# Gated cross-attention followed by a capacity-limited top-two expert feed-forward layer

A Trainium2 kernel in raw Bass, and a series of changes to it. Each change is traced through the code, then its result is given.

The kernel runs cross-attention for eight batches of 512 tokens and then sends each token through its chosen experts out of eight. Attention is a chain of `Body` schedules, `START`, `FIRST`, a `Fori` over `MIDDLE`, `LAST` and `END`; each of a batch's 32 steps treats one head and one block of 128 queries, with projection and routing jobs of this and the neighbouring batches placed beside it. Every job fills one place of the two-bank PSUM `ring`: the tensor engine raises `filled`; for "q", "k", "v", "o" and "x" the scalar engine copies a high part, and the vector engine subtracts it to form the low part and raises `drained` for the bank; the scalar engine alone drains "h", and the vector engine alone drains "l", "r" and "w". The expert phase works on chunks of 256 tokens, with SiLU on the scalar engine and the product and its low part on the vector engine. Each engine has its own instruction stream, and only counting semaphores, many with thresholds from `at(b, per_batch, n)`, order one against another.

## The inputs

The reference program's inputs, by name, type and shape:

~~~text
x: float32 [8, 512, 256]
ctx_1024: float32 [8, 1024, 256]
g_xattn: float32 [1]
g_ffn: float32 [1]
L0_xattn_Wq: float32 [256, 512]
L0_xattn_Wk: float32 [256, 512]
L0_xattn_Wv: float32 [256, 512]
L0_xattn_Wo: float32 [512, 256]
L0_xattn_bo: float32 [256]
L0_ffn_router_weight: float32 [8, 256]
L0_ffn_ff_pre_act_weight: float32 [8, 1024, 256]
L0_ffn_gate_weight: float32 [8, 1024, 256]
L0_ffn_ff_post_act_weight: float32 [8, 256, 1024]
~~~

## The kernel

This version passes the check below. Parts that the changes do not touch are left out, as marked.

~~~python
from contextlib import ExitStack
from copy import copy
import concourse.bass as bass
from concourse import mybir
from concourse.bass import ds
F32 = mybir.dt.float32
F32R = mybir.dt.float32r
BF16 = mybir.dt.bfloat16
I32 = mybir.dt.int32
U32 = mybir.dt.uint32
ALU = mybir.AluOpType
ACT = mybir.ActivationFunctionType
AX = mybir.AxisListType
P = 128
B, N, D = 8, 512, 256
M = 1024
H, DH = 8, 64
INNER = H * DH
T = B * N
KC = D // P
QT = N // P
KT = M // P
UNITS = H * QT
PAIRS = H // 2
SCALE = DH ** -0.5
LN_EPS = 1e-5
E = 8
GROUPS = P // E
GT = T // GROUPS
FF = 1024
FC = FF // P
EPS = 1.1920929e-07
CAPACITY = (T * 2 * 5 + 4 * E - 1) // (4 * E)
WEIGHT_BITS = 30
CHUNK = 256
ST = CHUNK // P
MOST_CHUNKS = 2 * T // CHUNK + 2 * E
PAD = 2 * CHUNK
ROWS = T + PAD
RW = D + 4
JOBS = {
    0: [("q", 1, 0)], 1: [("k", 1, 0)], 2: [("k", 1, 1)], 3: [("w", 1, 0)], 5: [("w", 1, 1)],
    6: [("v", 1, 0)], 7: [("v", 1, 1)], 8: [("q", 2, 0)], 9: [("h", 0, 0)], 10: [("k", 2, 0)],
    11: [("h", 1, 0)], 12: [("k", 2, 1)], 13: [("l", 0, 0)], 14: [("v", 1, 2)], 15: [("v", 1, 3)],
    16: [("q", 3, 0)], 17: [("k", 3, 0), ("r", 0, 0)], 18: [("k", 3, 1)], 19: [("w", 0, 0)],
    20: [("x", 0, 0)], 21: [("w", 0, 1)], 22: [("x", 1, 0)], 24: [("v", 0, 0)], 25: [("v", 0, 1)],
    26: [("v", 0, 2)], 27: [("q", 0, 0)], 28: [("v", 0, 3)], 29: [("k", 0, 0)], 30: [("k", 0, 1)],
}
GATE_STEPS = 23
RANK_STEPS = 5
CONSTS = 15
END_STEPS = 18
class Body:
    def __init__(self, b, prev, own, nxt, offset, before):
        self.b, self.prev, self.own, self.nxt, self.before = b, prev, own, nxt, before
        self.steps, place = [], offset
        for u in range(UNITS if own or nxt else END_STEPS):
            mine = []
            if u % 2 == 0 and (prev if u < 4 else own):
                mine.append(("o", ((u - 4) % UNITS) // 2, 0))
            for job in JOBS.get(u, []):
                if job[0] in "hlr" or job[:2] == ("w", 1):
                    wanted = prev
                elif job[0] in "xqkv" and u >= 20:
                    wanted = nxt
                else:
                    wanted = own
                if wanted:
                    mine.append(job)
            self.steps.append([(job, place + i) for i, job in enumerate(mine)])
            place += len(mine)
        self.end = place
        self.where = {job: c for step in self.steps for job, c in step}
    def of(self, b):
        body = copy(self)
        body.b = b
        return body
    def place(self, job):
        if job[0] != "x" and job[1] > 0:
            return self.where[job]
        return self.before.where[job] - RING
RING = Body(1, True, True, True, 0, None).end
START = Body(-1, False, False, True, RING, None)
FIRST = Body(0, False, True, True, START.end - RING, START)
MIDDLE = Body(1, True, True, True, FIRST.end - RING, None)
MIDDLE.before = MIDDLE
LAST = Body(B - 1, True, True, False, MIDDLE.end - RING, MIDDLE)
END = Body(B, True, False, False, LAST.end - RING, LAST)
assert RING % 2 == 0 and MIDDLE.end - RING == FIRST.end - RING
def at(b, per_batch, n):
    return b * per_batch + n
def until(eng, sem, value):
    if not isinstance(value, int) or value > 0:
        eng.wait_ge(sem, value)
def build(nc, x, ctx_t, g_attn, g_ffn, wq, wk, wv, wo, bo, rw_t, w1_t, wg_t, w2_t, out):
    lists = nc.dram_tensor("lists", (E * ROWS, RW), F32, kind="Internal").ap()
    weights_of = nc.dram_tensor("weights_of", (E * ROWS, 1), F32, kind="Internal").ap()
    with ExitStack() as ctx:
        def sem(name):
            return ctx.enter_context(nc.semaphore(name))
        def tile(where, name, shape, dt=F32):
            return where.enter_context(nc.sbuf_tensor(name, shape, dt))
# ... lines 103 to 158 left out
        attn.close()
        moe = ExitStack()
        w_raw = [tile(moe, f"{n}_raw", [P, KC * FF]) for n in ("w1", "wg", "w2")]
        w_h = [[tile(moe, f"{n}_h{i}", [P, KC * FF], F32R) for n in ("w1", "wg", "w2")]
               for i in range(2)]
        w_l = [[tile(moe, f"{n}_l{i}", [P, KC * FF], F32R) for n in ("w1", "wg", "w2")]
               for i in range(2)]
        e_rows = tile(moe, "e_rows", [P, ST, RW])
        et_h = tile(moe, "et_h", [P, KC, CHUNK], F32R)
        et_l = tile(moe, "et_l", [P, KC, CHUNK], F32R)
        silu = tile(moe, "silu", [P, CHUNK])
        act_f = tile(moe, "act_f", [P, 2, CHUNK])
        act_h = tile(moe, "act_h", [P, FC, CHUNK], F32R)
        act_l = tile(moe, "act_l", [P, FC, CHUNK], F32R)
        y = tile(moe, "y", [P, ST, D])
        pad_rows = tile(moe, "pad_rows", [P, PAD // P, RW])
        zeros = tile(moe, "zeros", [P, PAD // P, D])
        y_weight = tile(moe, "y_weight", [P, ST])
        next_token = tile(moe, "next_token", [P, ST])
        y_token = tile(moe, "y_token", [P, ST], U32)
        y_at = tile(moe, "y_at", [P, ST], U32)
        e_base = tile(moe, "e_base", [P, 1])
        by_expert = tile(moe, "by_expert", [P, GT])
        work = tile(moe, "work", [P, 5, GT])
        threshold = tile(moe, "threshold", [P, 1], I32)
        candidate = tile(moe, "candidate", [P, 1], I32)
        raised = tile(moe, "raised", [P, 1], I32)
# ... lines 186 to 192 left out
        scores = banks.enter_context(nc.psum_tensor("scores", [P, 2, M], F32))
        turned = banks.enter_context(nc.psum_tensor("turned", [P, 2, N], F32))
        ring = banks.enter_context(nc.psum_tensor("ring", [P, 2, 512], F32))
        banks.close()
        banks = ExitStack()
        ffn1 = banks.enter_context(nc.psum_tensor("ffn1", [P, 4, 2, CHUNK], F32))
        e_turned = banks.enter_context(nc.psum_tensor("e_turned", [P, KC, CHUNK], F32))
        ffn2 = banks.enter_context(nc.psum_tensor("ffn2", [P, ST, 512], F32))
        misc = banks.enter_context(nc.psum_tensor("misc", [P, 512], F32))
# ... lines 202 to 276 left out
        def alone(eng):
            eng.sem_inc(waited, 1)
        def wait_filled(eng, body, c):
            eng.wait_ge(filled, at(body.b, RING, c + 1))
        def wait_drained(eng, body, c):
            until(eng, drained[c % 2], at(body.b, RING // 2, c // 2 + 1))
        def wait_all_drained(eng, body, places):
            for bank in range(2):
                of_bank = [c for c in places if c % 2 == bank]
                if of_bank:
                    wait_drained(eng, body, max(of_bank))
        def batches(eng, run):
            run(START)
            run(FIRST)
            with eng.Fori(1, B - 1) as b:
                run(MIDDLE.of(b))
            run(LAST)
            run(END)
# ... lines 295 to 312 left out
        def _(sp):
# ... lines 314 to 346 left out
            def run(body):
                b = body.b
                if body is START:
                    start()
                    return
                if body.nxt:
                    sp.wait_ge(ctx_split, at(b, 2, 2))
                    alone(sp)
                    load_ctx(b + 1, 0)
                if body.prev:
                    wait_drained(sp, body, body.where[("w", 1, 1)])
                    alone(sp)
                    store_sum(b - 1)
                    sp.wait_ge(sum_stored, at(b, 16, 0))
                    alone(sp)
                    sp.wait_ge(normed[1], at(b, QT, 0))
                    alone(sp)
                else:
                    load_wo()
                if body.own:
                    load_x(b, x_sum, sum_loaded)
                if body.nxt:
                    if body.prev:
                        wait_filled(sp, body, body.where[("l", 0, 0)])
                        alone(sp)
                    else:
                        wait_filled(sp, body, body.place(("x", 1, 0)))
                        alone(sp)
                    load_x(b + 1, x_in, x_loaded)
                    sp.wait_ge(ctx_split, at(b, 2, 3))
                    alone(sp)
                    load_ctx(b + 1, 1)
                elif body.own:
                    wait_filled(sp, body, body.where[("k", 3, 1)])
                    alone(sp)
                    for i in range(3):
                        load_w(sp, i, 0, w_first[i])
# ... lines 384 to 424 left out
        def _(pool):
# ... lines 426 to 465 left out
            def split_ctx(b, half):
# ... lines 467 to 469 left out
                nc.gpsimd.tensor_scalar(ctx_h[:, :, part], ctx_raw[:, :, :], 1.0, 1.0,
                                        ALU.mult, ALU.mult).then_inc(ctx_hi, 1)
                pool.wait_ge(ctx_hi, at(b, 2, half + 1))
                nc.gpsimd.tensor_tensor(ctx_l[:, :, part], ctx_raw[:, :, :],
# ... lines 474 to 479 left out
            def normalise(which, b, src, dst):
                pool.wait_ge(ln_ready[which], at(b, 1, 1))
                alone(pool)
                for q in range(QT):
                    nc.gpsimd.tensor_scalar(dst[:, q, 0:D], src[:, q, :],
                                            norm[:, which, 4, q:q + 1], norm[:, which, 5, q:q + 1],
                                            ALU.mult, ALU.add).then_inc(normed[which], 1)
            def scatter(b, i):
                q, k = i // 2, i % 2
# ... lines 489 to 494 left out
            def run(body):
                b = body.b
                for u in range(len(body.steps)):
                    if body.own:
                        pool.wait_ge(rec_done, at(b, UNITS, u + 1))
                        alone(pool)
                        nc.gpsimd.tensor_scalar(probs[:, u % 2, :], probs[:, u % 2, :],
                                                row_rec[:, u % 2:u % 2 + 1], 1.0, ALU.mult, ALU.mult)\
                            .then_inc(scaled, 1)
                    if body.prev:
                        if u == 6:
                            power(1, b - 1)
                        if u == 7:
                            normalise(1, b - 1, x_sum, rows)
                        if UNITS - 10 <= u < UNITS - 2:
                            scatter(b - 1, u - (UNITS - 10))
                        if u == UNITS - 1:
                            pool.wait_ge(listed, at(b - 1, 16 * 2 * QT, 16 * 2 * QT))
                            alone(pool)
                    if body.own and u == 12:
                        pool.wait_ge(sum_loaded, at(b, 16, 16))
                        pool.wait_ge(bias_done, 1)
                        nc.gpsimd.tensor_tensor(
                            x_sum[:, :, :], x_sum[:, :, :],
                            bias_o[:, :].unsqueeze(1).to_broadcast([P, QT, D]), ALU.add)\
                            .then_inc(biased, 1)
                    if body.nxt:
                        if u == 16:
                            power(0, b + 1)
                        if u == 18:
                            normalise(0, b + 1, x_in, x_in)
                        if u == 20:
                            if body.own:
                                wait_filled(pool, body, body.where[("k", 3, 1)])
                            split_ctx(b + 1, 0)
                        if u == 22:
                            split_ctx(b + 1, 1)
                if body is END:
                    for i in range(2 * QT):
                        scatter(b - 1, i)
            batches(pool, run)
            def split_w(e, i, parity):
# ... lines 537 to 541 left out
                nc.gpsimd.tensor_scalar(w_h[parity][i][:, :], w_raw[i][:, :], 1.0, 1.0,
                                        ALU.mult, ALU.mult).then_inc(w_hi, 1)
                pool.wait_ge(w_hi, at(e, 3, i + 1))
                nc.gpsimd.tensor_tensor(w_l[parity][i][:, :], w_raw[i][:, :],
# ... lines 546 to 619 left out
        def _(pe):
# ... lines 621 to 623 left out
            def make_scores(body, u):
                b, h, q = body.b, u // QT, u % QT
                buf, ab = (h // 2) % 2, h % 2
                if u % (2 * QT) == 0:
                    wait_all_drained(pe, body, [body.place(("q", h // 2, 0))] +
                                     [body.place(("k", h // 2, keys)) for keys in range(2)])
                until(pe, exp_done, at(b, UNITS, u - 1))
# ... lines 631 to 638 left out
            def turn(body, n):
                pe.wait_ge(scaled, at(body.b, UNITS, n + 1))
                for j in range(2):
                    until(pe, pt_lo, at(body.b, 2 * UNITS, 2 * n - 1 + j))
                    for i in range(4):
                        kt = 4 * j + i
                        last = nc.tensor.transpose(turned[:, j, i * P:(i + 1) * P],
                                                   probs[:, n % 2, kt * P:(kt + 1) * P], ident[:, :])
                    last.then_inc(turned_done, 1)
            def wait_for_job(body, u, what):
                kind, i, j = what
                b = body.b
                reads = []
                if kind == "o":
                    m = i - 2 * H if u < 4 else i
                    pe.wait_ge(pt_lo, at(b, 2 * UNITS, 4 * m + 4))
                    if i % H == 0:
                        reads = [body.place(("v", i // H, keys)) for keys in range(4)]
                if kind == "w":
                    if body is FIRST and i == 0 and j == 0:
                        pe.wait_ge(weights_split, 5)
                    reads = [body.where[("o", H * i + H - 2 + j, 0)]]
                if kind == "x":
                    pe.wait_ge(normed[0], at(b + 1, QT, QT))
                if kind == "v" and i == 0 and j % 2 == 0:
                    pe.wait_ge(ctx_split, at(b + 1, 2, 1 + j // 2))
                    if body is START:
                        pe.wait_ge(weights_split, 3)
                if kind == "q" and i == 0:
                    reads = [body.where[("x", 0, 0)], body.where[("x", 1, 0)]]
                if kind == "h":
                    pe.wait_ge(normed[1], at(b - 1, QT, 2 * i + 2))
                if kind == "l":
                    reads = [body.where[("h", 0, 0)], body.where[("h", 1, 0)]]
                if kind == "r":
                    pe.wait_ge(chosen_done, at(b - 1, 1, 1))
                return reads
            def do_job(what, bank):
                kind, i, j = what
                if kind == "q":
                    cols = slice(i * P, (i + 1) * P)
                    for kc in range(KC):
                        last = passes(bank, (wq_h[:, kc, cols], wq_l[:, kc, cols]),
                                      (xt_h[:, kc, :], xt_l[:, kc, :]), kc == 0, kc == KC - 1)
                if kind == "k":
                    cols, keys = slice(i * P, (i + 1) * P), slice(j * 512, (j + 1) * 512)
                    for kc in range(KC):
                        last = passes(bank, (wk_h[:, kc, cols], wk_l[:, kc, cols]),
                                      (ctx_h[:, kc, keys], ctx_l[:, kc, keys]), kc == 0, kc == KC - 1)
                if kind == "v":
                    cols = slice(i * 256, (i + 1) * 256)
# ... lines 690 to 729 left out
                if kind == "o":
                    h, m = i // 2, i % 2
                    for kt in range(KT):
                        for part in (pt_h, pt_l):
                            last = nc.tensor.matmul(bank[:, 0:2 * P], v_hl[:, kt, h, :],
                                                    part[:, m, kt, :],
                                                    start=kt == 0 and part is pt_h,
                                                    stop=kt == KT - 1 and part is pt_l)
                last.then_inc(filled, 1)
            def run(body):
                for u, jobs in enumerate(body.steps):
                    if body.own:
                        make_scores(body, u)
                    if body.prev if u < 2 else body.own:
                        turn(body, u - 2)
                    for what, c in jobs:
                        reads = wait_for_job(body, u, what)
                        wait_all_drained(pe, body, reads + [c - 2])
                        do_job(what, ring[:, c % 2, :])
            pe.wait_ge(consts, CONSTS)
            pe.wait_ge(small_loaded, 64)
            batches(pe, run)
            pe.wait_ge(list_row_done, B)
            for half in range(2):
                last = nc.tensor.transpose(misc[:, half * P:(half + 1) * P],
                                           assigned[:, :, half::2], ident[:, :])
            last.then_inc(gathered, 1)
# ... lines 757 to 784 left out
            def down(g, c, parity):
                pe.wait_ge(act_lo, g * FC + c + 1)
                for st in range(ST):
                    if c == 0:
# ... lines 789 to 819 left out
        def _(act):
            act.sem_inc(y_done[0], 1)
            def hi(dst, src):
                return nc.scalar.activation(dst, src, ACT.Copy)
            def split_raw(i, raw, dst, loads):
                act.wait_ge(raw_loaded[i], 16 * loads)
                hi(dst, raw).then_inc(raw_hi, 1)
            def drain(body, u, what, c):
                kind, i, j = what
                if kind in "lrw":
                    return
                bank = ring[:, c % 2, :]
                wait_filled(act, body, c)
                if kind == "h":
                    hi(x_in[:, 2 * i:2 * i + 2, :].rearrange("p q d -> p (q d)"), bank)\
                        .then_inc(drained[c % 2], 1)
                    return
                if kind == "q":
                    for ab in range(2):
                        for half in range(2):
                            last = hi(q_h[half * DH:(half + 1) * DH, i % 2, ab, :],
                                      bank[ab * DH:(ab + 1) * DH, :])
                if kind == "k":
                    for ab in range(2):
                        head = slice(ab * DH, (ab + 1) * DH)
                        last = hi(k_st[head, i % 2, ab, j * 512:(j + 1) * 512], bank[head, :])
                if kind == "v":
                    last = hi(v_hl[:, 2 * j:2 * j + 2, 4 * i:4 * i + 4, 0:DH],
                              bank.rearrange("p (t h d) -> p t h d", t=2, d=DH))
                if kind == "o":
                    toks = slice((i % 2) * 2 * P, (i % 2 + 1) * 2 * P)
                    last = hi(ot_h[:, (i // 2) % 4, toks], bank[:, 0:2 * P])
                if kind == "x":
                    last = hi(xt_h[:, i, :], bank)
                last.then_inc(hi_done[kind], 1)
            def run(body):
                b = body.b
                for u, jobs in enumerate(body.steps):
                    if body is START and u == 19:
                        flat = x_sum[:, :, :].rearrange("p q d -> p (q d)")
                        for i, (dst, raw) in enumerate(((wq_h, probs[:, 0, :]), (wk_h, probs[:, 1, :]),
                                                        (wv_h, flat))):
                            split_raw(i, raw, dst[:, :, :].rearrange("p c n -> p (c n)"), 1)
                    if body is FIRST and u in (5, 8):
                        half = (u - 5) // 3
                        split_raw(3 + half, x_sum[:, :, :], wo_h[:, half * 4:half * 4 + 4, :], 2)
                    if body.prev if u < 2 else body.own:
                        n = u - 2
                        toks = slice((n % 2) * P, (n % 2 + 1) * P)
                        for j in range(2):
                            act.wait_ge(turned_done, at(b, 2 * UNITS, 2 * n + j + 1))
                            hi(pt_h[:, (n // 2) % 2, 4 * j:4 * j + 4, toks],
                               turned[:, j, :].rearrange("p (k t) -> p k t", t=P)).then_inc(pt_hi, 1)
                    if body.own:
                        act.wait_ge(neg_done, at(b, UNITS, u + 1))
                        nc.scalar.activation(probs[:, u % 2, :], scores[:, u % 2, :], ACT.Exp,
                                             bias=neg_max[:, u % 2:u % 2 + 1], scale=SCALE,
                                             accum_out=row_sum[:, u % 2:u % 2 + 1])\
                            .then_inc(exp_done, 1)
                    if body.prev and u == 14:
                        wait_drained(act, body, body.where[("l", 0, 0)])
                        nc.scalar.activation(gate[:, 1, :, :], gate[:, 0, :, :], ACT.Exp)\
                            .then_inc(gate_exp, 1)
                    for what, c in jobs:
                        drain(body, u, what, c)
            act.wait_ge(small_loaded, 64)
            nc.scalar.activation(tanh_g[:, :], tanh_g[:, :], ACT.Tanh).then_inc(tanh_done, 1)
            batches(act, run)
            def finish(n):
                act.wait_ge(weight_here, n * (16 * ST))
                act.wait_ge(ffn2_done, n * ST)
                act.wait_ge(added, n * (16 * ST))
                nc.scalar.activation(y[:, 0, :], ffn2[:, 0, 0:D], ACT.Copy,
                                     scale=y_weight[:, 0:1]).then_inc(y_done[0], 1)
            def chunk(g, follows):
                act.wait_ge(e_turned_done, g + 2)
                act.wait_ge(ffn1_done, g * FC + 1)
                hi(et_h[:, :, :], e_turned[:, :, :]).then_inc(et_hi, 1)
                for c in range(FC):
                    act.wait_ge(ffn1_done, g * FC + c + 2)
                    nc.scalar.activation(silu[:, :], ffn1[:, c % 4, 1, :], ACT.Silu)\
                        .then_inc(silu_done, 1)
                    act.wait_ge(act_done, g * FC + c + 5)
                    hi(act_h[:, c, :], act_f[:, c % 2, :]).then_inc(act_hi, 1)
                    if c == 0 and follows:
                        finish(g)
            act.wait_ge(table_done, 1)
            with act.Fori(0, E) as e:
                chunks = act.value_load(table[0:1, 0, ds(e, 1)], min_val=2, max_val=T // CHUNK)
                before = act.value_load(table[0:1, 1, ds(e, 1)], min_val=0, max_val=MOST_CHUNKS)
                chunk(act.snap(before + 0), False)
                with act.Fori(1, chunks) as j:
                    chunk(act.snap(before + j), True)
                finish(act.snap(before + chunks))
        @block.vector
        def _(v):
            v.sem_inc(y_done[1], 1)
            v.sem_inc(token_seen, 1)
            v.sem_inc(act_done, 4)
            def lo(dst, src, hi_part):
                return nc.vector.tensor_tensor(dst, src, hi_part.bitcast(F32), ALU.subtract)
            def split_raw(i, raw, dst, hi_part):
                v.wait_ge(raw_hi, i + 1)
                lo(dst, raw, hi_part).then_inc(weights_split, 1)
            def layer_stats(which, b, src):
                for q in range(QT):
                    last = nc.vector.bn_stats(stats[:, which, q, :], src[:, q, :])
                last.then_inc(ln_seq[which], 1)
                v.wait_ge(ln_seq[which], at(b, 4, 1))
                alone(v)
                for q in range(QT):
                    last = nc.vector.bn_aggr(mean_var[:, which, q, :], stats[:, which, q, :])
                last.then_inc(ln_seq[which], 1)
                v.wait_ge(ln_seq[which], at(b, 4, 2))
                nc.vector.tensor_scalar(norm[:, which, 0, :], mean_var[:, which, :, 1], LN_EPS, None,
                                        ALU.add).then_inc(var_done[which], 1)
            def layer_scale(which, b):
                var, y0, w0, w1, scale, shift = (norm[:, which, k, :] for k in range(6))
                v.wait_ge(pow_done[which], at(b, 1, 1))
                nc.vector.scalar_tensor_tensor(w0, y0, -0.5, y0, ALU.mult, ALU.mult)\
                    .then_inc(ln_seq[which], 1)
                v.wait_ge(ln_seq[which], at(b, 4, 3))
                nc.vector.tensor_tensor(w1, w0, var, ALU.mult).then_inc(ln_seq[which], 1)
                v.wait_ge(ln_seq[which], at(b, 4, 4))
                nc.vector.scalar_tensor_tensor(scale, w1, 1.5, y0, ALU.add, ALU.mult)\
                    .then_inc(scaled_ln[which], 1)
                v.wait_ge(scaled_ln[which], at(b, 1, 1))
                nc.vector.scalar_tensor_tensor(shift, mean_var[:, which, :, 0], -1.0, scale,
                                               ALU.mult, ALU.mult).then_inc(ln_ready[which], 1)
            def route(b):
                def after(n):
                    v.wait_ge(gate_seq, at(b, GATE_STEPS, n))
                def step(ins):
                    ins.then_inc(gate_seq, 1)
                def wide(t):
                    return t.unsqueeze(2).to_broadcast([P, QT, E])
                ranks = rev[:, :].unsqueeze(1).to_broadcast([P, QT, E])
                expd, prob, equal, others, mask, part = (gate[:, k, :, :] for k in range(1, 7))
                best = gate1[:, 0:2, :]
                v.wait_ge(gate_exp, at(b, 1, 1))
                step(nc.vector.reduce_sum(gate1[:, 3, :], expd, AX.X))
                after(2)
                step(nc.vector.reciprocal(gate1[:, 4, :], gate1[:, 3, :]))
                after(3)
                step(nc.vector.tensor_tensor(prob, expd, wide(gate1[:, 4, :]), ALU.mult))
                after(4)
                for k, of in enumerate((prob, others)):
                    step(nc.vector.reduce_max(gate1[:, k, :], of, AX.X))
                    after(5 + 6 * k)
                    step(nc.vector.tensor_tensor(equal, of, wide(gate1[:, k, :]), ALU.is_equal))
                    after(6 + 6 * k)
                    step(nc.vector.tensor_tensor(part, equal, ranks, ALU.mult))
                    after(7 + 6 * k)
                    step(nc.vector.reduce_max(gate1[:, 5, :], part, AX.X))
                    after(8 + 6 * k)
                    step(nc.vector.tensor_tensor(oh[:, k, :, :], ranks, wide(gate1[:, 5, :]),
                                                 ALU.is_equal))
                    after(9 + 6 * k)
                    if k == 0:
                        step(nc.vector.scalar_tensor_tensor(others, oh[:, 0, :, :], -2.0, prob,
                                                            ALU.mult, ALU.add))
                        after(10)
                nc.vector.tensor_tensor(chosen[:, :, :], oh[:, 0, :, :], oh[:, 1, :, :], ALU.add)\
                    .then_inc(chosen_done, 1)
                step(nc.vector.scalar_tensor_tensor(mask, oh[:, 0, :, :], -1.0, oh[:, 1, :, :],
                                                    ALU.add, ALU.add))
                step(nc.vector.tensor_tensor(gate1[:, 6, :], gate1[:, 0, :], gate1[:, 1, :], ALU.add))
                after(17)
                step(nc.vector.tensor_scalar(gate1[:, 7, :], gate1[:, 6, :], EPS, None, ALU.max))
                after(18)
                step(nc.vector.reciprocal(gate1[:, 3, :], gate1[:, 7, :]))
                after(19)
                step(nc.vector.tensor_tensor(
                    gate1[:, 4:6, :], best, gate1[:, 3, :].unsqueeze(1).to_broadcast([P, 2, QT]),
                    ALU.mult))
                after(20)
                step(nc.vector.tensor_tensor(
                    oh_x[:, :, :, :], oh[:, :, :, :],
                    gate1[:, 4:6, :].unsqueeze(3).to_broadcast([P, 2, QT, E]), ALU.mult))
                after(21)
                step(nc.vector.tensor_tensor(part, mask, oh_x[:, 0, :, :], ALU.add))
                after(22)
                step(nc.vector.tensor_tensor(
                    assigned[:, :, ds(b * QT, QT)].rearrange("p e q -> p q e"), part,
                    oh_x[:, 1, :, :], ALU.add))
            def place_rows(body, c):
# ... lines 1006 to 1021 left out
                nc.vector.tensor_tensor(oh_x[:, :, :, :], oh[:, :, :, :],
                                        gate[:, 7, :, :].unsqueeze(1).to_broadcast([P, 2, QT, E]),
                                        ALU.mult).then_inc(rank_seq, 1)
                after(4)
                nc.vector.reduce_sum(row_f[:, :, :], oh_x[:, :, :, :], AX.X).then_inc(rank_seq, 1)
                after(5)
                nc.vector.tensor_copy(list_row[:, :, :], row_f[:, :, :]).then_inc(list_row_done, 1)
            def drain(body, u, what, c):
                kind, i, j = what
                bank = ring[:, c % 2, :]
                if kind == "h":
                    return
                if kind == "r":
                    place_rows(body, c)
                    return
                if kind == "l":
                    logits = bank[:, 0:QT * E].rearrange("p (q e) -> p q e", e=E)
                    wait_filled(v, body, c)
                    nc.vector.reduce_max(gate1[:, 2, :], logits, AX.X).then_inc(gate_seq, 1)
                    v.wait_ge(gate_seq, at(body.b - 1, GATE_STEPS, 1))
                    nc.vector.tensor_tensor(gate[:, 0, :, :], logits,
                                            gate1[:, 2, :].unsqueeze(2).to_broadcast([P, QT, E]),
                                            ALU.subtract).then_inc(drained[c % 2], 1)
                    return
                if kind == "w":
                    if i == 0 and j == 0:
                        v.wait_ge(biased, at(body.b, 1, 1))
                        v.wait_ge(tanh_done, 1)
                    if i == 1:
                        wait_drained(v, body, body.before.where[("w", 0, j)] - RING)
                    wait_filled(v, body, c)
                    part = x_sum[:, 2 * j:2 * j + 2, :].rearrange("p q d -> p (q d)")
                    nc.vector.scalar_tensor_tensor(part, bank, tanh_g[:, 0:1], part,
                                                   ALU.mult, ALU.add).then_inc(drained[c % 2], 1)
                    return
                b, n = of_batch(body, what, u)
                wait_hi(v, kind, b, n)
                if kind == "q":
                    for ab in range(2):
                        for half in range(2):
                            head = slice(ab * DH, (ab + 1) * DH)
                            last = lo(q_l[half * DH:(half + 1) * DH, i % 2, ab, :], bank[head, :],
                                      q_h[head, i % 2, ab, :])
                if kind == "k":
                    for ab in range(2):
                        head, other = slice(ab * DH, (ab + 1) * DH), slice((1 - ab) * DH, (2 - ab) * DH)
                        keys = slice(j * 512, (j + 1) * 512)
                        last = lo(k_st[other, i % 2, ab, keys], bank[head, :],
                                  k_st[head, i % 2, ab, keys])
                if kind == "v":
                    part = v_hl[:, 2 * j:2 * j + 2, 4 * i:4 * i + 4, :]
                    last = lo(part[:, :, :, DH:P], bank.rearrange("p (t h d) -> p t h d", t=2, d=DH),
                              part[:, :, :, 0:DH])
                if kind == "o":
                    toks = slice((i % 2) * 2 * P, (i % 2 + 1) * 2 * P)
                    last = lo(ot_l[:, (i // 2) % 4, toks], bank[:, 0:2 * P],
                              ot_h[:, (i // 2) % 4, toks])
                if kind == "x":
                    last = lo(xt_l[:, i, :], bank, xt_h[:, i, :])
                last.then_inc(drained[c % 2], 1)
            def run(body):
                b = body.b
                for u, jobs in enumerate(body.steps):
                    k = u % 2
                    if body is START and u == 19:
                        flat = x_sum[:, :, :].rearrange("p q d -> p (q d)")
                        for i, (dst, hp, raw) in enumerate(((wq_l, wq_h, probs[:, 0, :]),
                                                            (wk_l, wk_h, probs[:, 1, :]),
                                                            (wv_l, wv_h, flat))):
                            split_raw(i, raw, dst[:, :, :].rearrange("p c n -> p (c n)"),
                                      hp[:, :, :].rearrange("p c n -> p (c n)"))
                        v.wait_ge(tanh_done, 1)
                        nc.vector.tensor_scalar(bias_o[:, :], bias_o[:, :], tanh_g[:, 0:1], None,
                                                ALU.mult).then_inc(bias_done, 1)
                    if body is FIRST and u in (5, 8):
                        half = (u - 5) // 3
                        part = slice(half * 4, half * 4 + 4)
                        split_raw(3 + half, x_sum[:, :, :], wo_l[:, part, :], wo_h[:, part, :])
                    if body.own:
                        v.wait_ge(scores_done, at(b, UNITS, u + 1))
                        nc.vector.reduce_max(row_max[:, k:k + 1],
                                             scores[:, k, :].rearrange("p (a c) -> p a c", a=2),
                                             AX.XY).then_inc(max_done, 1)
                        v.wait_ge(max_done, at(b, UNITS, u + 1))
                        nc.vector.tensor_scalar(neg_max[:, k:k + 1], row_max[:, k:k + 1], -SCALE, None,
                                                ALU.mult).then_inc(neg_done, 1)
                    if body.prev if u < 2 else body.own:
                        n = u - 2
                        toks = slice((n % 2) * P, (n % 2 + 1) * P)
                        for j in range(2):
                            v.wait_ge(pt_hi, at(b, 2 * UNITS, 2 * n + j + 1))
                            lo(pt_l[:, (n // 2) % 2, 4 * j:4 * j + 4, toks],
                               turned[:, j, :].rearrange("p (k t) -> p k t", t=P),
                               pt_h[:, (n // 2) % 2, 4 * j:4 * j + 4, toks]).then_inc(pt_lo, 1)
                    if body.own:
                        v.wait_ge(exp_done, at(b, UNITS, u + 1))
                        nc.vector.reciprocal(row_rec[:, k:k + 1], row_sum[:, k:k + 1])\
                            .then_inc(rec_done, 1)
                    for what, c in jobs:
                        drain(body, u, what, c)
                    if body.prev:
                        if u == 6:
                            wait_drained(v, body, body.where[("w", 1, 1)])
                            layer_stats(1, b - 1, x_sum)
                        if u == 7:
                            layer_scale(1, b - 1)
                        if u == 14:
                            route(b - 1)
                    if body.nxt:
                        if u == 15:
                            v.wait_ge(x_loaded, at(b + 1, 16, 16))
                            layer_stats(0, b + 1, x_in)
                        if u == 17:
                            layer_scale(0, b + 1)
            v.wait_ge(consts, CONSTS)
            batches(v, run)
            def own(ins):
                ins.then_inc(search_seq, 1)
            v.wait_ge(drained[END.where[("r", 0, 0)] % 2],
                      at(B, RING // 2, END.where[("r", 0, 0)] // 2 + 1))
            own(nc.vector.tensor_tensor(table_f[:, 0, :], list_end[:, :], expert_row[:, :],
                                        ALU.subtract))
# ... lines 1144 to 1207 left out
            v.wait_ge(search_seq, 18)
            nc.vector.tensor_tensor(keep, by_expert[:, :], room, ALU.mult).then_inc(kept, 1)
            v.wait_ge(wsum_done, 1)
            own(nc.vector.tensor_scalar(rank, misc[:, GT:2 * GT], EPS, None, ALU.max))
# ... lines 1212 to 1215 left out
            nc.vector.scalar_tensor_tensor(by_expert[:, :], keep, tanh_g[:, 1:2], room,
                                           ALU.mult, ALU.mult).then_inc(fw_done, 1)
            def finish(n):
                v.wait_ge(weight_here, n * (16 * ST))
                v.wait_ge(ffn2_done, n * ST + 1)
                v.wait_ge(added, n * (16 * ST))
                nc.vector.tensor_scalar(y[:, 1, :], ffn2[:, 1, 0:D], y_weight[:, 1:2], None,
                                        ALU.mult).then_inc(y_done[1], 1)
            def see_tokens(loaded):
                v.wait_ge(rows_loaded, loaded)
                nc.vector.tensor_copy(next_token[:, :], e_rows[:, :, D]).then_inc(token_seen, 1)
            def chunk(g, follows):
                v.wait_ge(et_hi, g + 1)
                lo(et_l[:, :, :], e_turned[:, :, :], et_h[:, :, :]).then_inc(et_lo, 1)
                for c in range(FC):
                    v.wait_ge(silu_done, g * FC + c + 1)
                    nc.vector.tensor_tensor(act_f[:, c % 2, :], ffn1[:, c % 4, 0, :], silu[:, :], ALU.mult)\
                        .then_inc(act_done, 1)
                    v.wait_ge(act_hi, g * FC + c + 1)
                    lo(act_l[:, c, :], act_f[:, c % 2, :], act_h[:, c, :]).then_inc(act_lo, 1)
                    if c == 0 and follows:
                        finish(g)
                    if c == 4:
                        v.wait_ge(added, g * (16 * ST) + 16 * ST)
                        v.wait_ge(token_seen, g + 2)
                        nc.vector.tensor_copy(y_token[:, :], next_token[:, :]).then_inc(token_copied, 1)
                        v.wait_ge(token_copied, g + 1)
                        nc.vector.tensor_scalar(y_at[:, :], next_token[:, :], e_base[:, 0:1], None,
                                                ALU.add).then_inc(token_done, 1)
# ... lines 1245 to 1259 left out
def kernel(x, ctx_1024, g_xattn, g_ffn, L0_xattn_Wq, L0_xattn_Wk, L0_xattn_Wv, L0_xattn_Wo,
# ... lines 1261 to 1265 left out
    def flat(a, rows):
        return np.ascontiguousarray(np.asarray(a)).reshape(rows, -1)
    def turned(a):
        return np.swapaxes(np.asarray(a), -1, -2)
    arrays = {
# ... lines 1271 to 1281 left out
    args = {name: nc.dram_tensor(name, a.shape, mybir.dt.from_np(a.dtype), kind="ExternalInput").ap()
            for name, a in arrays.items()}
    out = nc.dram_tensor("out", (ROWS, D), F32, kind="ExternalOutput").ap()
# ... lines 1285 to 1288 left out
~~~

## The check

Each version is built for the chip and then run in the instruction-level simulator with its race detector on. The run must end, and the outputs must be finite and agree with the reference within bounds. A version can fail by a data race (a PSUM bank conflict among them), a semaphore race, a deadlock, NaN or inf, wrong values, a read of memory that it has not written, or a refusal by the build. The simulator fills memory that was never written with NaN and refuses most reads of bytes that still belong to an earlier tile.

## Change 1, to the kernel above

~~~diff
--- before.py
+++ after.py
@@ -1,5 +1,4 @@
 from contextlib import ExitStack
-from copy import copy
 import concourse.bass as bass
 from concourse import mybir
 from concourse.bass import ds
@@ -49,10 +48,11 @@
 GATE_STEPS = 23
 RANK_STEPS = 5
 CONSTS = 15
-END_STEPS = 18
+END_STEPS = 19
 class Body:
     def __init__(self, b, prev, own, nxt, offset, before):
         self.b, self.prev, self.own, self.nxt, self.before = b, prev, own, nxt, before
+        self.offset = offset
         self.steps, place = [], offset
         for u in range(UNITS if own or nxt else END_STEPS):
             mine = []
@@ -71,10 +71,10 @@
             place += len(mine)
         self.end = place
         self.where = {job: c for step in self.steps for job, c in step}
+    def results(self, u):
+        return self.steps[u - 1] if u > 0 else []
     def of(self, b):
-        body = copy(self)
-        body.b = b
-        return body
+        return Body(b, self.prev, self.own, self.nxt, self.offset, self.before)
     def place(self, job):
         if job[0] != "x" and job[1] > 0:
             return self.where[job]
@@ -854,7 +854,9 @@
                 last.then_inc(hi_done[kind], 1)
             def run(body):
                 b = body.b
-                for u, jobs in enumerate(body.steps):
+                for u in range(len(body.steps)):
+                    for what, c in body.results(u):
+                        drain(body, u - 1, what, c)
                     if body is START and u == 19:
                         flat = x_sum[:, :, :].rearrange("p q d -> p (q d)")
                         for i, (dst, raw) in enumerate(((wq_h, probs[:, 0, :]), (wk_h, probs[:, 1, :]),
@@ -876,12 +878,10 @@
                                              bias=neg_max[:, u % 2:u % 2 + 1], scale=SCALE,
                                              accum_out=row_sum[:, u % 2:u % 2 + 1])\
                             .then_inc(exp_done, 1)
-                    if body.prev and u == 14:
+                    if body.prev and u == 15:
                         wait_drained(act, body, body.where[("l", 0, 0)])
                         nc.scalar.activation(gate[:, 1, :, :], gate[:, 0, :, :], ACT.Exp)\
                             .then_inc(gate_exp, 1)
-                    for what, c in jobs:
-                        drain(body, u, what, c)
             act.wait_ge(small_loaded, 64)
             nc.scalar.activation(tanh_g[:, :], tanh_g[:, :], ACT.Tanh).then_inc(tanh_done, 1)
             batches(act, run)
@@ -1079,10 +1079,17 @@
                 if kind == "x":
                     last = lo(xt_l[:, i, :], bank, xt_h[:, i, :])
                 last.then_inc(drained[c % 2], 1)
+            def low_turned(b, n, j):
+                toks = slice((n % 2) * P, (n % 2 + 1) * P)
+                v.wait_ge(pt_hi, at(b, 2 * UNITS, 2 * n + j + 1))
+                lo(pt_l[:, (n // 2) % 2, 4 * j:4 * j + 4, toks],
+                   turned[:, j, :].rearrange("p (k t) -> p k t", t=P),
+                   pt_h[:, (n // 2) % 2, 4 * j:4 * j + 4, toks]).then_inc(pt_lo, 1)
             def run(body):
                 b = body.b
-                for u, jobs in enumerate(body.steps):
+                for u in range(len(body.steps)):
                     k = u % 2
+                    jobs = body.results(u)
                     if body is START and u == 19:
                         flat = x_sum[:, :, :].rearrange("p q d -> p (q d)")
                         for i, (dst, hp, raw) in enumerate(((wq_l, wq_h, probs[:, 0, :]),
@@ -1102,30 +1109,32 @@
                         nc.vector.reduce_max(row_max[:, k:k + 1],
                                              scores[:, k, :].rearrange("p (a c) -> p a c", a=2),
                                              AX.XY).then_inc(max_done, 1)
+                    turns = body.prev if u < 2 else body.own
+                    if jobs:
+                        drain(body, u - 1, *jobs[0])
+                    elif turns:
+                        low_turned(b, u - 2, 0)
+                    if body.own:
                         v.wait_ge(max_done, at(b, UNITS, u + 1))
                         nc.vector.tensor_scalar(neg_max[:, k:k + 1], row_max[:, k:k + 1], -SCALE, None,
                                                 ALU.mult).then_inc(neg_done, 1)
-                    if body.prev if u < 2 else body.own:
-                        n = u - 2
-                        toks = slice((n % 2) * P, (n % 2 + 1) * P)
-                        for j in range(2):
-                            v.wait_ge(pt_hi, at(b, 2 * UNITS, 2 * n + j + 1))
-                            lo(pt_l[:, (n // 2) % 2, 4 * j:4 * j + 4, toks],
-                               turned[:, j, :].rearrange("p (k t) -> p k t", t=P),
-                               pt_h[:, (n // 2) % 2, 4 * j:4 * j + 4, toks]).then_inc(pt_lo, 1)
+                    for what, c in jobs[1:]:
+                        drain(body, u - 1, what, c)
+                    if turns:
+                        if jobs:
+                            low_turned(b, u - 2, 0)
+                        low_turned(b, u - 2, 1)
                     if body.own:
                         v.wait_ge(exp_done, at(b, UNITS, u + 1))
                         nc.vector.reciprocal(row_rec[:, k:k + 1], row_sum[:, k:k + 1])\
                             .then_inc(rec_done, 1)
-                    for what, c in jobs:
-                        drain(body, u, what, c)
                     if body.prev:
                         if u == 6:
                             wait_drained(v, body, body.where[("w", 1, 1)])
                             layer_stats(1, b - 1, x_sum)
                         if u == 7:
                             layer_scale(1, b - 1)
-                        if u == 14:
+                        if u == 15:
                             route(b - 1)
                     if body.nxt:
                         if u == 15:
~~~

The scalar and vector engines now drain each step's ring results one step later, `END_STEPS` becomes 19, the gate `Exp` and `route` move to step 15, and `Body.of` rebuilds the body. Two things are to be checked: whether every ring place is still drained exactly once in every body, `END` included, and whether the drain placed between `max_done` and `neg_done` closes no cycle of waits among the engines.

`RING` is 46. In a 32-step body the last jobs, `("o", 13, 0)` and `("k", 0, 1)`, stand at step 30, and `results(u)` for u = 1 to 31 returns `steps[0]` to `steps[30]`. `END` holds `("r", 0, 0)` at step 17; with 19 steps, `results(18)` returns it, and its own step 18 is empty. The vector engine takes `jobs[0]` and `jobs[1:]`, the whole list. `__init__` only stores `b`, so the rebuilt body keeps its places. Each place is drained once.

Between `max_done` and `neg_done` the vector engine waits for high parts of step u - 1, for `filled` itself where the job is "l" or "w", or for `pt_hi` of unit u - 2; `("w", 0, 0)` also waits for `biased`, which the pool engine raises at its step 12. The scalar engine issues the high parts and `pt_hi` before its step-u `Exp`, which needs `neg_done`. `filled` of step u - 1 comes from matmuls issued before `make_scores(body, u)`. `turn(body, u - 2)` needs `scaled`, which follows `rec_done` of vector step u - 2, and `pt_lo` from vector step u - 1. No step holds over two jobs, so a wait on `c - 2` reaches back to step u - 1 or earlier. "l" is drained at vector step 14, before `route` at 15. Every wait points backwards, and no circle closes.

Verdict: it passes the check.

Result: the version passed the check.

## Change 2, to the kernel above

This one passes the check and is taken as given; a later change starts from it.

~~~diff
--- before.py
+++ after.py
@@ -653,11 +653,12 @@
                     m = i - 2 * H if u < 4 else i
                     pe.wait_ge(pt_lo, at(b, 2 * UNITS, 4 * m + 4))
                     if i % H == 0:
-                        reads = [body.place(("v", i // H, keys)) for keys in range(4)]
+                        for keys in range(4):
+                            wait_drained(pe, body, body.place(("v", i // H, keys)))
                 if kind == "w":
                     if body is FIRST and i == 0 and j == 0:
                         pe.wait_ge(weights_split, 5)
-                    reads = [body.where[("o", H * i + H - 2 + j, 0)]]
+                    wait_drained(pe, body, body.where[("o", H * i + H - 2 + j, 0)])
                 if kind == "x":
                     pe.wait_ge(normed[0], at(b + 1, QT, QT))
                 if kind == "v" and i == 0 and j % 2 == 0:
@@ -665,7 +666,8 @@
                     if body is START:
                         pe.wait_ge(weights_split, 3)
                 if kind == "q" and i == 0:
-                    reads = [body.where[("x", 0, 0)], body.where[("x", 1, 0)]]
+                    wait_drained(pe, body, body.where[("x", 0, 0)])
+                    wait_drained(pe, body, body.where[("x", 1, 0)])
                 if kind == "h":
                     pe.wait_ge(normed[1], at(b - 1, QT, 2 * i + 2))
                 if kind == "l":
~~~

## Change 3, on top of change 1

~~~diff
--- before.py
+++ after.py
@@ -1118,12 +1118,14 @@
                         v.wait_ge(max_done, at(b, UNITS, u + 1))
                         nc.vector.tensor_scalar(neg_max[:, k:k + 1], row_max[:, k:k + 1], -SCALE, None,
                                                 ALU.mult).then_inc(neg_done, 1)
-                    for what, c in jobs[1:]:
-                        drain(body, u - 1, what, c)
-                    if turns:
-                        if jobs:
-                            low_turned(b, u - 2, 0)
-                        low_turned(b, u - 2, 1)
+                    if body.prev if u < 2 else body.own:
+                        n = u - 2
+                        toks = slice((n % 2) * P, (n % 2 + 1) * P)
+                        for j in range(2):
+                            v.wait_ge(pt_hi, at(b, 2 * UNITS, 2 * n + j + 1))
+                            lo(pt_l[:, (n // 2) % 2, 4 * j:4 * j + 4, toks],
+                               turned[:, j, :].rearrange("p (k t) -> p k t", t=P),
+                               pt_h[:, (n // 2) % 2, 4 * j:4 * j + 4, toks]).then_inc(pt_lo, 1)
                     if body.own:
                         v.wait_ge(exp_done, at(b, UNITS, u + 1))
                         nc.vector.reciprocal(row_rec[:, k:k + 1], row_sum[:, k:k + 1])\
~~~

The vector engine's code between `neg_done` and the `exp_done` wait, which drained `jobs[1:]` and called `low_turned`, is replaced by an inline loop writing `pt_l` for both `j`. Two things are to be checked: whether every entry of `body.results(u)` is drained on the vector engine, and whether `pt_lo` rises exactly once for each `n` and `j`.

Step 6 of `FIRST` holds `("o", 1, 0)` as place 13 and `("v", 1, 0)` as place 14. At u = 7 only `jobs[0]` is drained now, so place 14 never raises `drained[0]`. Place 16 needs 8 there, and 7 is all that arrives: a deadlock in the making. An earlier step breaks first.

At u = 2 and u = 3 of `FIRST`, `jobs` has one entry, so the inline loop alone writes `pt_l`. At u = 4 `jobs` is `steps[3]`, empty because `("w", 1, 0)` needs `prev`. The `elif turns` branch runs `low_turned(b, u - 2, 0)`, which writes `pt_l[:, 1, 0:4, 0:128]` after `pt_hi` reaches 5. The loop then takes n = 2, j = 0, passes the same wait for 5, and writes the same slice.

Between the two stands the wait on `max_done`, raised by the `reduce_max` that precedes `low_turned`. The first write is therefore not awaited, and the writes to `pt_l` race. `pt_lo` rises three times for n = 2, so `turn(body, 3)` can see 6 before `turned[:, 1, :]` has been read.

Verdict: it fails with a data race.

Result: the version failed with a data race.

~~~text
RaceCondition: Single-core race (core 0)
WRITE(pt_l) without proper synchronization with prior op WRITE(pt_l) which is DVE instruction #57, but this WRITE is only synchronized with DVE instructions through #56.
Prior Instruction I-7536 : DVE TensorTensor wait:S[pt_hi]>=5 out=[dt.float32r@pt_l_set+2048:[[4096, 128], [256, 4], [1, 128]]] in=[dt.float32@turned_set:[[1024, 128], [1, 512]], dt.float32@pt_h_set+2048:[[4096, 128], [256, 4], [1, 128]]] op=AluOpType.subtract  update:S[pt_lo]++1
Current Instruction I-7540 : DVE TensorTensor wait:S[pt_hi]>=5 out=[dt.float32r@pt_l_set+2048:[[4096, 128], [256, 4], [1, 128]]] in=[dt.float32@turned_set:[[1024, 128], [1, 512]], dt.float32@pt_h_set+2048:[[4096, 128], [256, 4], [1, 128]]] op=AluOpType.subtract  update:S[pt_lo]++1
~~~

## Change 4, on top of change 2

~~~diff
--- before.py
+++ after.py
@@ -653,8 +653,7 @@
                     m = i - 2 * H if u < 4 else i
                     pe.wait_ge(pt_lo, at(b, 2 * UNITS, 4 * m + 4))
                     if i % H == 0:
-                        for keys in range(4):
-                            wait_drained(pe, body, body.place(("v", i // H, keys)))
+                        reads = [body.place(("v", i // H, keys)) for keys in range(4)]
                 if kind == "w":
                     if body is FIRST and i == 0 and j == 0:
                         pe.wait_ge(weights_split, 5)
@@ -671,10 +670,10 @@
                 if kind == "h":
                     pe.wait_ge(normed[1], at(b - 1, QT, 2 * i + 2))
                 if kind == "l":
-                    reads = [body.where[("h", 0, 0)], body.where[("h", 1, 0)]]
+                    wait_drained(pe, body, body.where[("h", 0, 0)])
+                    wait_drained(pe, body, body.where[("h", 1, 0)])
                 if kind == "r":
                     pe.wait_ge(chosen_done, at(b - 1, 1, 1))
-                return reads
             def do_job(what, bank):
                 kind, i, j = what
                 if kind == "q":
@@ -745,8 +744,9 @@
                     if body.prev if u < 2 else body.own:
                         turn(body, u - 2)
                     for what, c in jobs:
-                        reads = wait_for_job(body, u, what)
-                        wait_all_drained(pe, body, reads + [c - 2])
+                        wait_for_job(body, u, what)
+                        if not (body is START and c < RING + 2):
+                            wait_drained(pe, body, c - 2)
                         do_job(what, ring[:, c % 2, :])
             pe.wait_ge(consts, CONSTS)
             pe.wait_ge(small_loaded, 64)
~~~

`wait_for_job` no longer returns `reads`, "l" jobs call `wait_drained` directly, "o" jobs assign `reads` again, and `run` waits for place `c - 2` alone, except for the first places of `START`. Two things are to be checked: whether the waits executed before an "o" job cover all four "v" places behind `v_hl`, and whether the `START` guard skips only waits that need no drain.

From place 49 of `START` on, every job of `run` waits for place `c - 2`, and the job before it waited for c - 3, so both banks are covered. A bank's count rises in place order, because place c is filled only after c - 2 is drained. `("o", 8, 0)` is place 31, preceded by waits for 28 and 29; its "v" places end at 23, or 24 in `FIRST`. `("o", 0, 0)` is place 7 in `MIDDLE` and `LAST`, behind waits for 4 and 5, with "v" places up to -3. In `FIRST` it is place 12, behind 9 and 10, with "v" places up to 6. The "v" subtraction reads the high half and raises `drained` with the low half written, so all of `v_hl` is ready although `reads` is unused.

`START` begins at place 46, and the guard skips places 46 and 47, the first fills of the two banks. Their thresholds are -23 + 23 = 0, for which `until` emitted nothing. Place 48 keeps its wait for place 46, threshold 1. "l" now waits for both "h" places itself. The guard removes only empty waits.

Verdict: it passes the check.

Result: the version passed the check.

## Change 5, on top of change 1

~~~diff
--- before.py
+++ after.py
@@ -878,7 +878,7 @@
                                              bias=neg_max[:, u % 2:u % 2 + 1], scale=SCALE,
                                              accum_out=row_sum[:, u % 2:u % 2 + 1])\
                             .then_inc(exp_done, 1)
-                    if body.prev and u == 15:
+                    if body.prev and u == 14:
                         wait_drained(act, body, body.where[("l", 0, 0)])
                         nc.scalar.activation(gate[:, 1, :, :], gate[:, 0, :, :], ACT.Exp)\
                             .then_inc(gate_exp, 1)
~~~

The scalar engine's gate `Exp`, with its wait for the "l" place to be drained, moves from step 15 to step 14, while the vector engine's `route` stays at step 15. Two things are to be checked: whether the vector engine can drain "l" into `gate[:, 0]` without needing anything the scalar engine issues after that wait, and whether earlier readers of `gate[:, 1]` are finished before the `Exp` overwrites it.

"l" is the only job of step 13, so at vector step 14 it is `jobs[0]` and is drained between `reduce_max` and `neg_max`. That drain waits for `filled` from the tensor engine's step 13 and for `gate_seq`, which its own `reduce_max` into `gate1[:, 2, :]` raises. The tensor job needed the "h" places, which the scalar engine drains at steps 10 and 12. At step 14 the scalar engine issues its `pt_hi` copies and the attention `Exp` before the wait on "l", so the vector engine's later `low_turned` and `exp_done` waits are served too. In `END` those are absent and the drain stands alone. Nothing issued after the wait is needed.

`gate[:, 1]` is `expd`, which `route` reads in a `reduce_sum` and in the product into `prob`. The vector engine passes `after(2)` and `after(4)` for these two, so both are complete before the next body's "l" drain. The gate `Exp` waits for that drain, which also supplies `gate[:, 0]`. `route` at step 15 finds `gate_exp` raised from step 14, and its waits close no circle.

Verdict: it passes the check.

Result: the version passed the check.
